# A change to a kernel

A Trainium2 kernel in Tile. Each change is traced through the code before it is run; then its result is given, and at the end why.

## The inputs

From the reference program:

~~~python
kernel_name = 'mk_macaron_d1_jaxref_r4_7f045b'
~~~

The reference program's inputs, by name, type and shape:

~~~text
L0_attn_hidden: float32 [8, 1024, 256]
L0_attn_Wk: float32 [64, 256]
L0_attn_Wv: float32 [64, 256]
L0_attn_Wq: float32 [64, 256]
L0_attn_Wo: float32 [256, 64]
L0_attn_ckw: float32 [64, 4]
L0_attn_ckb: float32 [64]
L0_attn_cvw: float32 [64, 4]
L0_attn_cvb: float32 [64]
L0_attn_cqw: float32 [64, 4]
L0_attn_cqb: float32 [64]
L0_attn_mW1: float32 [64, 64]
L0_attn_mW2: float32 [64, 64]
L0_attn_aW: float32 [64, 256]
L0_attn_ab: float32 [64]
L0_attn_eW: float32 [64, 256]
L0_attn_eb: float32 [64]
L0_attn_tW: float32 [64, 256]
L0_attn_tb: float32 [64]
L0_attn_norm_g: float32 [256]
L0_attn_gW: float32 [256, 256]
L0_attn_gb: float32 [256]
L0_ffn_gate_w: float32 [256, 8]
L0_ffn_w1: float32 [8, 256, 1024]
L0_ffn_w2: float32 [8, 1024, 256]
~~~

## The kernel

This version passes the check below. Parts that the changes do not touch are left out, as marked.

~~~python
import re
from contextlib import ExitStack
from types import SimpleNamespace
import concourse.bass as bass
import concourse.tile as tile
from concourse import mybir
from concourse.masks import make_identity, make_upper_triangular
from concourse._compat import with_exitstack
F32 = mybir.dt.float32
I32 = mybir.dt.int32
AF = mybir.ActivationFunctionType
ALU = mybir.AluOpType
AX = mybir.AxisListType
PSUM = bass.MemoryType.PSUM
DRAM = bass.MemoryType.DRAM
P = 128
B, S, H = 8, 1024, 256
NT = B * S
NI = NT // P
D = 64
NC = S // P
NP = 4
E, F, CAP = 8, 1024, 320
NS = 3
FC = F // P
LN_EPS = 1e-5
EPS = 1e-6
class Shared:
    def __init__(self, ctx, tc, gate_w):
        self.tc, self.nc = tc, tc.nc
        nc = self.nc
        self.engines = {e.engine for e in (nc.tensor, nc.vector, nc.scalar, nc.gpsimd)}
        cp = ctx.enter_context(tc.tile_pool(name="const", bufs=1))
        self.cp = cp
        self.ones = cp.tile([P, P], F32, name="ones")
        nc.gpsimd.memset(self.ones, 1.0)
        self.gw = cp.tile([P, 2, E], F32, name="gw")
        nc.sync.dma_start(self.gw, gate_w.rearrange("(c p) e -> p c e", p=P))
        self.ident = cp.tile([P, P], F32, name="ident")
        make_identity(nc, self.ident)
        self.center(self.gw)
        self.tri = cp.tile([P, P], F32, name="tri")
        make_upper_triangular(nc, self.tri)
        self.ntri = cp.tile([P, P], F32, name="ntri")
        nc.gpsimd.tensor_tensor(self.ntri, self.ones, self.tri, ALU.subtract)
        self.before = cp.tile([P, P], F32, name="before")
        nc.gpsimd.tensor_tensor(self.before, self.tri, self.ident, ALU.subtract)
        nc.gpsimd.memset(self.before[0:D, D:P], 0.0)
        self.nhalf = cp.tile([P, 16], F32, name="nhalf")
        nc.gpsimd.memset(self.nhalf, -0.5)
        self.second = self.Routed(cp, "b", lambda ap: ap.rearrange("p (b c) -> p c b", c=NC))
        self.rank = cp.tile([P, E, 1], F32, name="rank")
        for e in range(E):
            nc.gpsimd.memset(self.rank[:, e, :], float(E - e))
        self.jrow = cp.tile([P, NS * P], F32, name="jrow")
        self.jcol = cp.tile([P, NS], F32, name="jcol")
        exact = dict(allow_small_or_imprecise_dtypes=True)
        nc.gpsimd.iota(self.jrow, pattern=[[1, NS * P]], base=0, channel_multiplier=0, **exact)
        nc.gpsimd.iota(self.jcol, pattern=[[P, NS]], base=0, channel_multiplier=1, **exact)
        nc.gpsimd.tensor_scalar(self.jrow[:, CAP:], self.jrow[:, CAP:], float(-D), None, ALU.add)
        nc.gpsimd.tensor_scalar(self.jcol[D:, 2:3], self.jcol[D:, 2:3], float(-D), None, ALU.add)
        self.rows = cp.tile([P, 2, NS], F32, name="rows")
        nc.gpsimd.memset(self.rows[:, 0, :], 1.0)
        nc.gpsimd.memset(self.rows[:, 0, 2:3], 2.0)
        nc.gpsimd.memset(self.rows[:, 1, :], 0.0)
        nc.gpsimd.memset(self.rows[D:, 1, 2:3], 1.0)
    def idle(self, ps, n):
        for _ in range(n):
            self.nc.tensor.matmul(ps[:, : NS * P], lhsT=self.ident, rhs=self.jrow, start=True, stop=True)
    class Routed:
        def __init__(self, pool, name, by_tile=lambda ap: ap):
            self.dl = pool.tile([P, E, NI], F32, name=f"dl_{name}")
            self.mask = pool.tile([P, E, NI], F32, name=f"mask_{name}")
            self.r16 = pool.tile([P, NI], F32, name=f"r16_{name}")
            self.by_tile = by_tile
# ... lines 76 to 79 left out
    def inv_std(self, t, st, out):
        g, n = self.nc.gpsimd, t.shape[2]
        g.tensor_tensor(t[:, 0], st[:, :, 1], st[:, :, 4], ALU.subtract)
        g.tensor_tensor(t[:, 2], st[:, :, 2], st[:, :, 5], ALU.add)
        g.tensor_tensor(t[:, 0], t[:, 0], t[:, 0], ALU.mult)
        g.tensor_scalar(t[:, 0], t[:, 0], 64.0, H * LN_EPS, ALU.mult, ALU.add)
        g.tensor_tensor(t[:, 0], t[:, 0], t[:, 2], ALU.add)
        g.tensor_tensor(out, t[:, 0], self.nhalf[:, :n], ALU.pow)
    def center(self, gw):
        nc = self.nc
        self.gwc = self.cp.tile([P, 2, 32], F32, name="gwc")
        nc.gpsimd.memset(self.gwc, 0.0)
        off = self.cp.tile([P, 1, E], F32, name="off")
        with self.tc.tile_pool(name="cn_p", bufs=1, space=PSUM) as pp:
            ps = pp.tile([P, E], F32, name="ps")
            for k in range(2):
                nc.tensor.matmul(ps, lhsT=self.ones, rhs=gw[:, k, :], start=(k == 0), stop=(k == 1))
            nc.vector.tensor_scalar(off[:, 0, :], ps, -16.0 / H, None, ALU.mult)
        nc.vector.scalar_tensor_tensor(
            self.gwc[:, :, :E], gw, 16.0, off.to_broadcast([P, 2, E]), ALU.mult, ALU.add
        )
    def choose(self, pool, dl, mask, ranked=None, cut=lambda ap: ap):
        nc = self.nc
        n = dl.shape[2]
        full = [P, E, n]
# ... lines 105 to 109 left out
        nc.vector.tensor_tensor(dl, dl, top[:, 0:1, :].to_broadcast(full), ALU.subtract)
        nc.vector.scalar_tensor_tensor(
            ranked, dl, -(2.0**-25), self.rank.to_broadcast(full), ALU.is_ge, ALU.mult
        )
        nc.vector.tensor_reduce(top[:, 1, :], by_e(ranked), AX.X, ALU.max)
        first = cut(top[:, 1:2, :])
        nc.vector.tensor_tensor(mask, cut(ranked), first.to_broadcast(list(mask.shape)), ALU.is_equal)
class Slots:
    def __init__(self, sh, pool, bank, dr, routed):
        self.sh, self.pool, self.bank, self.dr, self.routed = sh, pool, bank, dr, routed
        self.get = pool.tile([P, E, NS], I32, name="get")
        self.put = pool.tile([P, E, NS], I32, name="put")
        self.dg = pool.tile([P, E // 2, P + 1], F32, name="dg")
        sh.nc.gpsimd.memset(self.dg[:, :, P : P + 1], float(P))
        prev = pool.tile([P, E, NI], F32, name="prev")
        sh.nc.gpsimd.memset(prev[:, :, 0:1], 0.0)
        sh.nc.vector.tensor_copy(prev[:, :, 1:], routed.mask[:, :, : NI - 1])
        flat = lambda m: m.rearrange("p e i -> p (e i)")
        self.mask, self.prev = flat(routed.mask), flat(prev)
    def exps(self):
        dl = self.routed.dl
        self.sh.nc.scalar.activation(dl, dl, AF.Exp)
    def totals(self):
        self.tot = self.pool.tile([P, 2, NI], F32, name="tot")
        self.sh.nc.vector.tensor_reduce(
            self.tot[:, 0], self.routed.dl.rearrange("p e i -> p i e"), AX.X, ALU.add
        )
    def gates(self):
        nc, routed, tot = self.sh.nc, self.routed, self.tot
        nc.vector.reciprocal(tot[:, 0], tot[:, 0])
        nc.vector.tensor_tensor(routed.by_tile(tot[:, 1]), tot[:, 0], routed.r16, ALU.mult)
# ... lines 141 to 147 stand in the diff
        self.gate = self.dr.tile([NT, 1], F32, name="gate_d")
        nc.sync.dma_start(self.gate.rearrange("(i p) o -> i (p o)", p=P), g)
    def begin(self, q, tag, between=lambda n: None):
        nc, sh, pool = self.sh.nc, self.sh, self.pool
        d_ps = self.bank(tag, "d_ps")
        two = slice(q * P, (q + 1) * P)
        nc.tensor.matmul(d_ps[:, :P], lhsT=self.mask[:, two], rhs=sh.tri, start=True, stop=False)
        nc.tensor.matmul(d_ps[:, :P], lhsT=self.prev[:, two], rhs=sh.ntri, start=False, stop=True)
        dg = self.dg[:, q, :]
        nc.scalar.copy(dg[:, :P], d_ps[:, :P])
        between(1)
        b_ps = self.bank(tag, "b_ps")
        nc.tensor.matmul(b_ps[:, 0:1], lhsT=sh.before, rhs=dg[:, P - 1 : P], start=True, stop=True)
        between(1)
# ... lines 162 to 164 left out
    def counts(self, q):
        nc = self.sh.nc
        self.count = [
            self.bank("t", "r_ps")[:, : NS * (P + 1)].rearrange("p (s r) -> p s r", s=NS)
# ... lines 169 to 180 left out
    def tokens(self, e):
        for _ in self.in_two(e):
            pass
    def in_two(self, e):
        nc, sh, pool = self.sh.nc, self.sh, self.pool
        rv = self.count[e % 2]
        tok = pool.tile([P, NS], F32, tag="tok", name="tok", bufs=2)
        upto = pool.tile([P, NS, P], F32, tag="upto", name="upto", bufs=2)
        for a, b in ((0, 1), (1, NS)) if e == 0 else ((0, NS),):
            t, rows = tok[:, a:b], [P, b - a, P]
            nc.vector.tensor_tensor(
                upto[:, a:b], rv[:, a:b, :P], sh.jcol[:, a:b].unsqueeze(2).to_broadcast(rows), ALU.is_le
            )
            nc.vector.tensor_reduce(t, upto[:, a:b], AX.X, ALU.add)
            yield
            nc.vector.scalar_tensor_tensor(t, t, float(-P), rv[:, a:b, P], ALU.add, ALU.add)
            nc.vector.tensor_scalar(self.get[:, e, a:b], t, float(NT - 1), None, ALU.min)
# ... lines 198 to 227 stand in the diff
    with ExitStack() as st:
        rp = st.enter_context(tc.tile_pool(name=f"{name}_r", bufs=1))
        ep = st.enter_context(tc.tile_pool(name=f"{name}_e", bufs=2))
        pp = st.enter_context(tc.tile_pool(name=f"{name}_p", bufs=2, space=PSUM))
        bank = lambda tag, name: pp.tile([P, 512], F32, tag=tag, name=name)
        slots = Slots(sh, rp, bank, dr, routed)
        dst_h = dst.rearrange("n (h d) -> (n h) d", h=2)
        def gather(e):
            xg = ep.tile([P, NS, H], F32, tag="xg", name="xg", bufs=4)
            for s in range(NS):
                nc.gpsimd.indirect_dma_start(
                    out=xg[:, s, :],
                    out_offset=None,
                    in_=src,
                    in_offset=bass.IndirectOffsetOnAxis(ap=slots.get[:, e, s : s + 1], axis=0),
                )
            return xg
        def gate_of(e):
            gate = ep.tile([P, NS], F32, tag="gate", name="gate", bufs=4)
            for s in range(NS):
                nc.gpsimd.indirect_dma_start(
                    out=gate[:, s : s + 1],
                    out_offset=None,
                    in_=slots.gate,
                    in_offset=bass.IndirectOffsetOnAxis(ap=slots.get[:, e, s : s + 1], axis=0),
                )
            return gate
        def center(xg, some=range(NS), xn=None):
            if xn is None:
                xn = ep.tile([P, NS, H], F32, tag="xn", name="xn")
            for s in some:
                ln = ep.tile([P, 8], F32, tag="ln", name="ln", bufs=4)
                nc.vector.bn_stats(ln[:, :6], xg[:, s, :])
# ... lines 261 to 278 stand in the diff
            nc.vector.tensor_tensor(t[:, 3], v[:, 2], t[:, 2], ALU.subtract)
            return t
        def keep(n):
            if n:
# ... lines 283 to 293 stand in the diff
                )
# ... lines 295 to 323 stand in the diff
            def relu(self, f, a=0):
                h = self.hT[:, f, a:]
                nc.scalar.activation(h, h, AF.Relu, scale=-1.0)
        st.enter_context(tc.manual_schedule(engines=sh.engines))
        keep(idle)
        slots.begin(0, "y", keep)
        slots.exps()
        slots.counts(0)
        rows, gates, xn = [], [], {}
# ... lines 333 to 398 stand in the diff
            py = bank("y", "py")
            xh = ep.tile([P, P], F32, tag="xh", name="xh")
            order = [f for f in range(FC) if f != FC - 2] + [FC - 2]
            for f in order:
                for h in range(2):
                    nc.tensor.matmul(
                        py[h * D : (h + 1) * D, :P],
                        lhsT=hT[:, f, 2 * P :],
                        rhs=b[:, f, h * P : (h + 1) * P],
                        start=(f == order[0]),
                        stop=(f == order[-1]),
                        skip_group_check=True,
                    )
            search(e, 0)
            for h in range(2):
                part = slice(h * D, (h + 1) * D)
# ... lines 415 to 420 stand in the diff
                out_offset=bass.IndirectOffsetOnAxis(ap=slots.put[:, e, 2:3], axis=0),
                in_=xh,
                in_offset=None,
# ... lines 424 to 431 stand in the diff
                    nc.tensor.matmul(
                        py[:, :H],
                        lhsT=hT[:, f, s * P : (s + 1) * P],
                        rhs=b[:, f, :],
                        start=(f == 0),
                        stop=(f == FC - 1),
                    )
# ... lines 439 to 446 stand in the diff
                    in_=xo[:, s, :],
                    in_offset=None,
                    bounds_check=NT - 1,
                    oob_is_err=False,
                )
def first_router(sh, rp, pool, src, routed):
    nc, tc = sh.nc, sh.tc
    G, T = 4, 4
    n = G * T
    s_v = src.rearrange("(i p) d -> p i d", p=P)
    with ExitStack() as st:
        pp = st.enter_context(tc.tile_pool(name="fr_p", bufs=4, space=PSUM))
        rows = []
        for i in range(0, NI, n):
            xt = rp.tile([P, n, H], F32, tag="xt", name="xt", bufs=NI // n)
            for g in range(G):
                nc.sync.dma_start(xt[:, g * T : (g + 1) * T, :], s_v[:, i + g * T : i + (g + 1) * T, :])
            rows.append(xt)
        for i in range(0, NI, n):
            xt = rows[i // n]
            for h in range(2):
# ... lines 468 to 470 left out
                for j in range(n // 2):
                    nc.vector.bn_stats(s6[:, j, :], xt[:, h * n // 2 + j, :])
# ... lines 473 to 475 left out
            for g in range(G):
                xT = pool.tile([P, 2, T * P], F32, tag="xT", name="xT", bufs=6)
                for c in range(2):
                    pt = pp.tile([P, T * P], F32, tag="t", name="pt")
                    for t in range(T):
                        nc.tensor.transpose(
                            pt[:, t * P : (t + 1) * P], xt[:, g * T + t, c * P : (c + 1) * P], sh.ident
                        )
                    nc.scalar.copy(xT[:, c, :], pt)
                xTs.append(xT)
            for c in range(2):
                for g in range(G):
# ... lines 488 to 496 left out
            nc.scalar.copy(lt, pl)
            pb = pp.tile([P, T * P], F32, tag="b", name="pb", bufs=2)
            for t in range(T):
                nc.tensor.transpose(pb[:, t * P : (t + 1) * P], lt[:, t * P : (t + 1) * P], sh.ident)
            for g in range(G):
                tiles = slice(i + g * T, i + (g + 1) * T)
                nc.vector.tensor_tensor(
                    routed.dl[:, :, tiles],
                    pb.rearrange("p (t g e) -> p g e t", t=T, g=G)[:, g, :E, :],
                    routed.r16[:, tiles].unsqueeze(1).to_broadcast([P, E, T]),
# ... lines 507 to 510 left out
    return rows
def copied(sh, rows, i, dst):
    n = NI // len(rows)
    d_v = dst.rearrange("(i p) d -> p i d", p=P)
    for g in range(0, n, 4):
        sh.nc.sync.dma_start(d_v[:, i * n + g : i * n + g + 4, :], rows[i][:, g : g + 4, :])
class Memory:
    def __init__(self, ctx, sh, i, x1, x2, out):
        self.sh, self.nc = sh, sh.nc
# ... lines 520 to 523 left out
        self.pool = ctx.enter_context(tc.tile_pool(name="at", bufs=2))
        self.outs = ctx.enter_context(tc.tile_pool(name="at_o", bufs=2))
        self.psum = ctx.enter_context(tc.tile_pool(name="at_p", bufs=2, space=PSUM))
        self.dram = ctx.enter_context(tc.tile_pool(name="at_d", bufs=2, space=DRAM))
# ... lines 528 to 531 left out
        def twice(name, cols, srcs):
            t = cp.tile([P, len(srcs), cols], F32, name=name)
            for r in range(2):
                for n, src in enumerate(srcs):
# ... lines 536 to 541 left out
        nc.sync.dma_start(self.w3[:, :, 3 * D : 4 * D], w_gt[:, :, H:])
        nc.sync.dma_start(self.w3[:, :, 4 * D :], w_in[:, :, 4 * D :])
        self.wg = const("wg", [P, 2, H], w_gt[:, :, 0:H])
        bg = const("bg", [P, 1, H], i["b_gt"][:, 0:H].partition_broadcast(P))
        self.bt = twice("bt", 1, [i["b_gt"][:, H:].rearrange("o d -> d o")])[:, 0, :]
        self.cw = twice("cw", 5, [i["conv"][0:D, 0, :], i["conv"][D:P, 0, :], i["conv"][0:D, 1, :]])
        self.bae = const("bae", [P, 1], i["b_ae"])
        ng = const("ng", [P, 1, H], i["norm_g"].partition_broadcast(P).unsqueeze(1))
        for w, n in ((self.w3, 6 * D), (self.wg, H)):
            ps = self.bank("pre", 2)
            for k in range(2):
                nc.tensor.matmul(ps[:, :n], lhsT=sh.ones, rhs=w[:, k, :], start=(k == 0), stop=(k == 1))
            for k in range(2):
                nc.vector.scalar_tensor_tensor(w[:, k, :], ps[:, :n], -1.0 / H, w[:, k, :], ALU.mult, ALU.add)
        nc.vector.tensor_scalar(self.w3, self.w3, 16.0, None, ALU.mult)
        nc.vector.scalar_tensor_tensor(
            self.wg, self.wg, 16.0, ng.to_broadcast([P, 2, H]), ALU.mult, ALU.mult
        )
        nc.vector.scalar_tensor_tensor(bg, bg, 1.0 / 16.0, ng, ALU.mult, ALU.mult)
        nc.vector.tensor_tensor(self.wg, self.wg, bg.to_broadcast([P, 2, H]), ALU.add)
        self.wo = twice("wo", H, [i["w_o"]])[:, 0, :]
# ... lines 563 to 575 left out
        nc.vector.tensor_copy(self.diag, sh.ident.unsqueeze(1).to_broadcast([P, B, P]))
# ... lines 577 to 579 left out
        st, n2 = self.new_state(), self.new_n2()
        nc.gpsimd.memset(st[:, :, :, 1], 0.0)
        for layer in range(2):
            nc.vector.tensor_copy(st[:, :, layer, 0, :], mw[:, layer : layer + 1, :].to_broadcast([P, NP, D]))
        nc.vector.tensor_copy(n2, mw[:, 2:3, :].to_broadcast([P, NP, D]))
        self.u = [SimpleNamespace(xt={}, kv={}, xr={}, gate={}, xo={}, lo={}, ms={}, rs={}, po={}, lo16={}, xrT={}) for _ in range(NC)]
        self.u[0].st, self.u[0].n2 = st, n2
        self.half = [slice(D * r, D * (r + 1)) for r in range(2)]
    def new_state(self):
        return self.pool.tile([P, NP, 2, 2, D], F32, tag="st", name="st")
    def new_n2(self):
        return self.pool.tile([P, NP, D], F32, tag="n2", name="n2")
    def bank(self, tag, bufs):
        return self.psum.tile([P, 512], F32, tag=tag, name=tag, bufs=bufs)
    def pre(self):
        return self.bank("pre", 2)
    def tail(self):
        return self.bank("tail", 2)
    def one(self):
        return self.bank("core1", 2)
# ... lines 600 to 609 left out
    def inv_std(self, st, n, tag):
        t = self.new(f"{tag}_t", (P, 4, n))
        g = self.nc.gpsimd
        g.tensor_tensor(t[:, 0], st[:, :, 1], st[:, :, 4], ALU.subtract)
        g.tensor_tensor(t[:, 1], st[:, :, 1], st[:, :, 4], ALU.add)
        g.tensor_tensor(t[:, 2], st[:, :, 2], st[:, :, 5], ALU.add)
        g.tensor_tensor(t[:, 0], t[:, 0], t[:, 0], ALU.mult)
        g.tensor_scalar(t[:, 0], t[:, 0], 64.0, H * LN_EPS, ALU.mult, ALU.add)
        g.tensor_tensor(t[:, 0], t[:, 0], t[:, 2], ALU.add)
        g.tensor_tensor(t[:, 3], t[:, 0], self.sh.nhalf[:, :n], ALU.pow)
        return t[:, 3], t[:, 1]
    def load(self, c, u, h):
        u.xt[h] = self.new("xt", (P, NP, H), bufs=3)
        self.nc.scalar.dma_start(u.xt[h], self.x1[c, :, NP * h : NP * (h + 1), :])
    def lx(self, c, u, n):
        self.once(u, "lx", lambda: self.new("lx_st", (P, B, 6)))
        for j in (2 * n, 2 * n + 1):
            self.nc.vector.bn_stats(u.lx[:, j, :], u.xt[j // NP][:, j % NP, :])
    def norm(self, c, u, _):
        u.r16, sums = self.inv_std(u.lx, B, "lx")
        u.nm = self.new("ln_nm", (P, B))
        g = self.nc.gpsimd
        g.tensor_scalar(u.nm, sums, -0.5, None, ALU.mult)
        g.tensor_tensor(u.nm, u.nm, u.r16, ALU.mult)
        g.tensor_scalar(u.nm, u.nm, 1.0 / 16.0, None, ALU.add)
    def xn(self, c, u, n):
        for j in (2 * n, 2 * n + 1):
            x = u.xt[j // NP][:, j % NP, :]
            self.nc.scalar.activation(x, x, AF.Identity, bias=u.nm[:, j : j + 1], scale=u.r16[:, j : j + 1])
    def turn(self, c, u, n):
        h, k = n // 2, n % 2
        self.once(u, "xT", lambda: self.new("xT", (P, 2, B * P)))
        ps = self.pre()
        for j in range(NP):
            self.nc.tensor.transpose(
                ps[:, j * P : (j + 1) * P], u.xt[h][:, j, k * P : (k + 1) * P], self.sh.ident
            )
        yield
        self.nc.scalar.copy(u.xT[:, k, h * 512 : (h + 1) * 512], ps)
    def ae(self, c, u, h):
        self.once(u, "sig", lambda: self.new("sig", (P, 2, 512), bufs=1))
        ps = self.pre()
        for k in range(2):
            self.nc.tensor.matmul(
                ps,
                lhsT=self.w3[:, k, 4 * D : 6 * D],
                rhs=u.xT[:, k, h * 512 : (h + 1) * 512],
# ... lines 657 to 678 left out
    def scan(self, out, m, x, at):
        self.nc.vector.tensor_tensor_scan(out, m, x, at, ALU.mult, ALU.add)
# ... lines 681 to 687 left out
    def spread(self, c, u, _):
        nc, new = self.nc, self.new
        kept = self.dram.tile([B, 5, P], F32, tag="kept", name="kept")
        nc.sync.dma_start(kept, u.few)
        u.a, u.eta = new("a", (P, B, P), bufs=1), new("eta", (P, B, P), bufs=1)
        for t, n in ((u.eta, 4), (u.a, 3)):
            nc.sync.dma_start(t, kept[:, n, :].partition_broadcast(P))
        u.ab, u.last = new("ab", (P, 2, NP, P)), new("last", (P, NP, 1))
        for r in range(2):
            of = kept.rearrange("(p r) n t -> r n p t", r=2)[r]
            for n in range(2):
                nc.sync.dma_start(u.ab[self.half[r], n], of[n].partition_broadcast(D))
            nc.sync.dma_start(u.last[self.half[r]], of[2][:, P - 1 : P].partition_broadcast(D))
# ... lines 701 to 707 left out
    def ends(self, c, u, _):
        u.ends = self.new("ends", (P, 3, B))
        self.nc.gpsimd.memset(u.ends[:, 0], 1.0)
        for n, t in enumerate((u.ct, u.eta)):
            self.nc.gpsimd.tensor_copy(u.ends[:, 1 + n], t[:, :, P - 1])
    def project(self, u, f):
        ps = self.pre()
        for k in range(2):
            for r in range(2):
                self.nc.tensor.matmul(
                    ps[self.half[r], :],
                    lhsT=self.w3[:, k, f * D : (f + 1) * D],
                    rhs=u.xT[:, k].rearrange("h (p r t) -> h p r t", p=NP, r=2)[:, :, r, :],
# ... lines 721 to 733 left out
    def kept(self, c, u, _):
        u.past = self.new("past", (P, 3, NP, 3))
        self.nc.gpsimd.tensor_copy(u.past, u.raws[:, :, :, P:])
    def proj(self, c, u, f):
        ps = self.project(u, f).rearrange("p (b t) -> p b t", b=NP)
        yield
        self.nc.scalar.copy(self.raw(u)[:, f, :, 3:], ps)
# ... lines 741 to 743 left out
    def tap(self, c, u, n):
        f, j = n // 3, n % 3
        self.nc.vector.scalar_tensor_tensor(
            u.kv[f], u.raws[:, f, :, j : j + P], self.cw[:, f, j : j + 1], u.kv[f], ALU.mult, ALU.add
# ... lines 748 to 760 left out
    def thm(self, c, u, _):
# ... lines 762 to 768 left out
        self.nc.scalar.copy(u.th, ps[:, 0:B])
    def rows(self, c, u, f):
# ... lines 771 to 807 left out
    def by_width(self, src, name):
        ps = self.one()
        v = src.rearrange("s (p r) d -> s p (r d)", r=2)
        for p in range(NP):
            self.nc.tensor.transpose(ps[:, p * P : (p + 1) * P], v[:, p], self.sh.ident)
        t = self.new(name, (P, NP, P), bufs=1)
        yield
        self.nc.scalar.copy(t, ps.rearrange("d (p s) -> d p s", p=NP))
        return t
    def zk(self, c, u, _):
        u.ehd = self.new("ehd", (P, 3, B, D), bufs=1)
        u.e, u.hk, u.dz = u.ehd[:, 0], u.ehd[:, 1], u.ehd[:, 2]
        zk = self.by_row(u.kv[0], u.st[:, :, 0, 0, :])
# ... lines 821 to 825 left out
    def ds(self, c, u, _):
        u.ds = self.new("ds", (P, B, D), bufs=1)
        self.nc.vector.scalar_tensor_tensor(u.ds, u.sg, -1.0, u.hk, ALU.add, ALU.mult)
        yield
        self.nc.gpsimd.tensor_tensor(u.ds, u.sg, u.ds, ALU.subtract)
    def pred(self, c, u, _):
        u.hkT = yield from self.by_width(u.hk, "hkT")
        yield
        pred = self.by_row(u.hkT, u.st[:, :, 1, 0, :])
# ... lines 835 to 842 left out
    def sq(self, c, u, n):
# ... lines 844 to 847 left out
        self.nc.vector.tensor_reduce(u.nr[:, n], sq, AX.X, ALU.add)
# ... lines 849 to 851 left out
    def clip(self, c, u, _):
        nc, n1 = self.nc, u.n1
        nc.vector.tensor_tensor(n1[:, 1], u.nr[:, 2], u.kn, ALU.mult)
        nc.vector.tensor_tensor(n1[:, 0], n1[:, 0], n1[:, 1], ALU.add)
# ... lines 856 to 861 left out
        nc.vector.tensor_tensor(u.c3, u.ends, cl.unsqueeze(1).to_broadcast([P, 3, B]), ALU.mult)
    def gc(self, c, u, layer):
        self.once(u, "gc", lambda: self.new("gc", (P, 2, B, 3, D), bufs=1))
        g = (u.dz, u.e)[layer]
        self.nc.vector.tensor_tensor(
            u.gc[:, layer],
            g.unsqueeze(2).to_broadcast([P, B, 3, D]),
            u.c3.rearrange("s n j -> s j n").unsqueeze(3).to_broadcast([P, B, 3, D]),
            ALU.mult,
        )
    def old(self, c, u, n):
        if c + 1 == NC:
            return
        g, st = self.nc.gpsimd, u.st
        at = lambda ap: ap.unsqueeze(3).to_broadcast([P, NP, 2, D])
        self.once(u, "go", lambda: self.new("go", (P, NP, 2, 2, D), bufs=1))
        if n == 0:
            g.tensor_tensor(u.go[:, :, :, 0], st[:, :, :, 0], at(u.ab[:, 0, :, P - 1 : P]), ALU.mult)
        if n == 1:
            g.tensor_tensor(u.go[:, :, :, 1], st[:, :, :, 1], at(u.ab[:, 1, :, P - 1 : P]), ALU.mult)
        if n == 2:
            g.tensor_tensor(u.go[:, :, :, 0], u.go[:, :, :, 0], u.go[:, :, :, 1], ALU.add)
        if n == 3:
            g.tensor_tensor(u.go[:, :, :, 1], st[:, :, :, 1], at(u.last), ALU.mult)
# ... lines 886 to 897 left out
    def state(self, c, u, _):
        if c + 1 == NC:
            return
        st = self.u[c + 1].st = self.new_state()
        flat = lambda ap: ap.rearrange("d p l n o -> d (p l n o)")
        self.nc.vector.tensor_tensor(flat(st), u.ps_w.rearrange("d k x -> d (k x)"), flat(u.go), ALU.add)
    def by_out(self, c, u, _):
# ... lines 905 to 907 left out
        for p in range(NP):
            for r in range(2):
                part = self.half[r]
                self.nc.tensor.matmul(
                    pn[part, p * D : (p + 1) * D],
                    lhsT=nx.st[part, p, 1, 0, :],
                    rhs=self.sh.ident[part, part],
# ... lines 915 to 919 left out
        self.nc.scalar.copy(nx.n2, pn[:, : NP * D].rearrange("d (p o) -> d p o", p=NP))
    def read(self, ps, u, layer, x):
        for n in range(2):
            for p in range(NP):
                for r in range(2):
                    part = self.half[r]
                    self.nc.tensor.matmul(
                        ps[part, p * P : (p + 1) * P],
                        lhsT=u.st[part, p, layer, n, :],
# ... lines 929 to 933 left out
    def read_new(self, ps, u, layer, weights):
        for p in range(NP):
            for r in range(2):
                j = 2 * p + r
                self.nc.tensor.matmul(
                    ps[self.half[r], p * P : (p + 1) * P],
                    lhsT=u.gc[:, layer, j, 0, :],
                    rhs=weights[:, j, :],
# ... lines 942 to 975 left out
    def rts(self, c, u, _):
# ... lines 977 to 979 left out
        self.nc.scalar.copy(u.rts, r)
    def xr(self, c, u, h):
        u.xr[h] = self.new("xr", (P, NP, H))
        self.nc.scalar.dma_start(u.xr[h], self.x1[c, :, NP * h : NP * (h + 1), :])
    def gate(self, c, u, n):
        u.gate[n] = self.new("gate", (P, 2, H), bufs=4)
        ps = self.pre()
        for q in range(2):
            j = 2 * n + q
            for k in range(2):
                self.nc.tensor.matmul(
                    ps[:, q * H : (q + 1) * H],
                    lhsT=u.xT[:, k, j * P : (j + 1) * P],
# ... lines 993 to 997 left out
        self.nc.scalar.copy(u.gate[n], ps.rearrange("p (n d) -> p n d", n=2))
    def wide(self, c, u, h):
        u.po[h] = [self.tail() for r in range(2)]
        for q in range(2):
            for r in range(2):
                part = self.half[r]
                self.nc.tensor.matmul(
                    u.po[h][r][:, q * H : (q + 1) * H], lhsT=u.rts[part, 2 * h + q, :], rhs=self.wo[part], start=True, stop=True
# ... lines 1006 to 1008 left out
        for j in range(NP):
            osq = self.new("osq", (P, H), bufs=1)
            self.nc.scalar.activation(osq, self.out_of(u, h, j), AF.Square, scale=1.0 / 16.0, accum_out=u.ms[h][:, j : j + 1])
    def out_of(self, u, h, j):
        return u.po[h][j % 2][:, j // 2 * H : (j // 2 + 1) * H]
    def rms(self, c, u, h):
        u.rs[h] = self.new("rs", (P, NP))
        self.nc.gpsimd.tensor_scalar(u.ms[h], u.ms[h], EPS, None, ALU.add)
        self.nc.gpsimd.tensor_tensor(u.rs[h], u.ms[h], self.sh.nhalf[:, :NP], ALU.pow)
    def xo(self, c, u, n):
        h, q = n // 2, n % 2
        if h not in u.xo:
            u.xo[h] = self.outs.tile([P, NP, H], F32, tag="xo", name="xo")
# ... lines 1022 to 1025 left out
    def add(self, c, u, n):
        h, two = n // 2, slice(2 * (n % 2), 2 * (n % 2) + 2)
        self.nc.gpsimd.tensor_tensor(u.xo[h][:, two], u.xo[h][:, two], u.xr[h][:, two], ALU.add)
# ... lines 1029 to 1041 left out
    def std(self, c, u, h):
        t = self.new("lo_t", (P, 3, NP))
        u.lo16[h] = self.sh.second.r16[:, c * B + NP * h : c * B + NP * (h + 1)]
        self.sh.inv_std(t, u.lo[h], u.lo16[h])
    def back_turn(self, c, u, n):
# ... lines 1047 to 1050 left out
        for j in range(NP):
            self.nc.tensor.transpose(ps[:, j * P : (j + 1) * P], u.xo[h][:, j, k * P : (k + 1) * P], self.sh.ident)
        yield
        self.nc.scalar.copy(u.xrT[h][:, k, :], ps)
    def logits(self, c, u, h):
# ... lines 1056 to 1068 left out
        self.nc.scalar.copy(lt, ps[:, :P])
        yield
        pb = self.tail()
        self.nc.tensor.transpose(pb[:, :P], lt, self.sh.ident)
        yield
        i = c * B + NP * h
        self.nc.vector.tensor_tensor(
            self.sh.second.dl[:, :, i : i + NP],
            pb[:, :P].rearrange("p (j e) -> p e j", j=NP)[:, :E, :],
            u.lo16[h].unsqueeze(1).to_broadcast([P, E, NP]),
            ALU.mult,
        )
    def choose(self, c, u, last):
        if c + 1 < NC:
            return
        second, n = self.sh.second, c * B
        mask = second.mask.rearrange("p e (b c) -> p e c b", c=NC)
        if last:
            self.sh.choose(self.pool, second.dl[:, :, n:], mask[:, :, c, :])
        else:
            scratch = self.new("xrT", (P, 2, 512), bufs=1).rearrange("p k x -> p (k x)")
            self.sh.choose(
                self.outs,
                second.dl[:, :, :n],
                mask[:, :, :c, :],
                scratch[:, : E * n].rearrange("p (e i) -> p e i", e=E),
# ... lines 1095 to 1105 left out
back_turn2-2 back_turn2-2 spread tap7 back_turn3-2 rts-1 back_turn3-2 rts-1 ds pred std1-2 tap8
logits1-2 rows0 logits1-2 by_out-1 kept lt logits1-2 ksq sq1 logits1-2 choose1-2 thm pred thm wide0-1 back
past+1 xn1+1 ds by_out-1 abq1 back qk wide0-1 ct back mq0 xn2+1 gate0-1 sq1 store0-2
"""
def attention(sh, i, x1, x2, out):
# ... lines 1111 to 1114 left out
    with ExitStack() as st:
        mem = Memory(st, sh, i, x1, x2, out)
        begun = {}
        st.enter_context(tc.manual_schedule(engines=sh.engines))
        for turn in range(-max(offs), NC - min(offs)):
            for name, n, off in order:
                c = turn + off
                if not 0 <= c < NC:
                    continue
                key = name, n, c
                if key in begun:
                    next(begun[key], None)
                    continue
                g = getattr(mem, name)(c, mem.u[c], n)
                if g is not None:
                    begun[key] = g
                    next(g, None)
@with_exitstack
def macaron(ctx, tc, i, out):
    sh = Shared(ctx, tc, i["gate_w"])
# ... lines 1135 to 1157 stand in the diff
    a = {k.split("_", 2)[2]: np.asarray(v) for k, v in inp.items()}
    cat = np.concatenate
    col = lambda x: x.reshape(-1, 1)
    o = {k: a[k] for k in ("hidden", "gate_w", "w1", "w2")}
    o["w_kv_qq_ae"] = cat([a[k].T for k in ("Wk", "Wv", "Wq", "Wq", "aW", "eW")], 1)
    o["w_gt"] = cat([a["gW"].T, a["tW"].T], 1)
    o["b_gt"] = cat([a["gb"], a["tb"]])[None]
    kv = cat([cat([a["ckw"], col(a["ckb"])], 1), cat([a["cvw"], col(a["cvb"])], 1)], 0)
    qq = cat([cat([a["cqw"], col(a["cqb"])], 1)] * 2, 0)
    o["conv"] = np.stack([kv, qq], 1)
    o["b_ae"] = col(cat([a["ab"], a["eb"]]))
# ... lines 1169 to 1171 left out
    return {f"{k}_in": np.ascontiguousarray(v) for k, v in o.items()}
def build(arrays):
    import concourse.bacc as bacc
    nc = bacc.Bacc("TRN2", target_bir_lowering=False, num_devices=1)
    ins = {
        k[: -len("_in")]: nc.dram_tensor(k, v.shape, mybir.dt.from_np(v.dtype), kind="ExternalInput").ap()
        for k, v in arrays.items()
    }
    out = nc.dram_tensor("out", (NT, H), F32, kind="ExternalOutput").ap()
# ... lines 1181 to 1183 left out
def kernel(**inputs):
# ... lines 1185 to 1188 left out
    return r.results[0]["out"].reshape(B, S, H)
~~~

## The check

Each version is built for the chip and then run in the instruction-level simulator with its race detector on. The run must end, and the outputs must be finite and agree with the reference within bounds. A version can fail by a data race, a semaphore race, a deadlock, NaN or inf, wrong values, a read of memory that it has not written, or a refusal by the build. The simulator fills memory that was never written with NaN and refuses most reads of bytes that still belong to an earlier tile. Tile gives a tile its slot at its first write; tiles of one tag take their slots in the order in which the code first writes them, while other ready work may be reordered; a deadlock over slots is found when the kernel is built. The race detector takes semaphore waits and drains, with what follows from them, as order. Queue order serves between TensorE's matmuls and transposes, except in the row-tile case below; on another engine it does not order a compute instruction's write after an earlier compute instruction's read, whatever the distance. It also counts as data races, when nothing orders them, two engines on one PSUM bank and 32-partition quadrant, reads included; two matmuls from different row tiles of one tiling mode into one bank and quadrant; and two Pool instructions in which different Q7 cores both read or both write the same 16 partitions, the cores being counted from each operand's start partition. A wait on an engine's compute instruction covers its earlier compute instructions. Most reads of SBUF or PSUM bytes last written under another tensor's name are refused, padding included.

## Change 1, to the kernel above

~~~diff
--- before.py
+++ after.py
@@ -141,7 +141,7 @@
         self.by_row = tot[:, 1]
     def spread(self):
         nc = self.sh.nc
-        t_ps = self.bank("t", "t_ps")
+        t_ps = self.bank("x", "t_ps")
         nc.tensor.transpose(t_ps[:NI, :P], self.by_row, self.sh.ident)
         g = self.pool.tile([NI, P], F32, name="gates")
         nc.scalar.activation(g, t_ps[:NI, :P], AF.Copy, scale=0.5 * 16.0)
@@ -198,30 +198,38 @@
         nc.vector.tensor_tensor(tok, tok, sh.rows[:, 0, :], ALU.mult)
         nc.vector.tensor_tensor(self.put[:, e, :], tok, sh.rows[:, 1, :], ALU.add)
 class Weights:
-    def __init__(self, nc, pool, w1, w2):
-        self.nc, self.pool, self.w1, self.w2, self.at, self.s = nc, pool, w1, w2, {}, {}
-    def load(self, e):
-        a = self.pool.tile([P, 2, F], F32, tag="w1", name="w1t")
+    def __init__(self, nc, pool, w1, w2, dr, kept, place=None):
+        self.nc, self.pool, self.w1, self.w2, self.dr, self.kept = nc, pool, w1, w2, dr, kept
+        self.a, self.b, self.s = {}, {}, {}
+        self.place = place or (lambda: pool.tile([P, 2, F], F32, tag="s", name="s"))
+    def first(self, e):
+        a = self.pool.tile([P, 2, F], F32, tag="w1", name="w1t", bufs=3)
         self.nc.sync.dma_start(a, self.w1[e].rearrange("(c p) f -> p c f", p=P))
-        b = self.pool.tile([P, FC, H], F32, tag="w2", name="w2t")
+        v = a.rearrange("p c (g i m) -> p c g i m", i=2, m=P)
+        self.a[e] = [[v[:, c, :, i, :] for c in range(2)] for i in range(2)]
+    def second(self, e):
+        b = self.b[e] = self.pool.tile([P, FC, H], F32, tag="w2", name="w2t")
         self.nc.sync.dma_start(b, self.w2[e].rearrange("(c p) d -> p c d", p=P))
-        self.at[e] = a, b
-    def parts(self, e):
-        v = self.at[e][0].rearrange("p c (g i m) -> p c g i m", i=2, m=P)
-        return [[v[:, c, :, i, :] for c in range(2)] for i in range(2)]
-    def sums(self, e, some):
-        (a11, a12), (a21, a22) = self.parts(e)
-        if e not in self.s:
-            self.s[e] = self.pool.tile([P, 4, FC // 2, P], F32, tag="s", name="s")
-        s = self.s[e]
-        for n in some:
-            x, y, op = (
+    def sums(self, e):
+        s = self.s[e] = self.place().rearrange("p a b -> p (a b)")[:, : 2 * F].rearrange(
+            "p (n g m) -> p n g m", n=4, m=P
+        )
+        if e in self.kept:
+            self.nc.sync.dma_start(s, self.kept[e])
+            return
+        (a11, a12), (a21, a22) = self.a[e]
+        for n, (x, y, op) in enumerate(
+            (
                 (a21, a22, ALU.add),
                 (s[:, 0], a11, ALU.subtract),
                 (a11, a21, ALU.subtract),
                 (a12, s[:, 1], ALU.subtract),
-            )[n]
+            )
+        ):
             self.nc.gpsimd.tensor_tensor(s[:, n], x, y, op)
+    def keep(self, e):
+        self.kept[e] = self.dr.tile([P, 4, FC // 2, P], F32, name=f"sums{e}")
+        self.nc.sync.dma_start(self.kept[e], self.s[e])
 def experts(sh, routed, src, dst, weights, dr, name, idle=0):
     nc, tc = sh.nc, sh.tc
     HC = CAP // 2
@@ -261,18 +269,20 @@
                 nc.vector.bn_aggr(ln[:, 6:], ln[:, :6])
                 nc.scalar.activation(xn[:, s, :], xg[:, s, :], AF.Identity, bias=ln[:, 6:7], scale=-1.0)
             return xn
-        def turn(xn, c, xT, between=lambda n: None):
-            pt = bank("t", "pt")
+        def turn(xn, halves, xT, tag="t", between=lambda n: None):
+            pts = {c: bank(tag, "pt") for c in halves}
             for s in range(NS):
                 m = min(P, CAP - s * P)
-                nc.tensor.transpose(
-                    pt[:, s * P : s * P + m], xn[:m, s, c * P : (c + 1) * P], sh.ident[:m, :m]
-                )
+                for c, pt in pts.items():
+                    nc.tensor.transpose(
+                        pt[:, s * P : s * P + m], xn[:m, s, c * P : (c + 1) * P], sh.ident[:m, :m]
+                    )
                 if s < NS - 1:
                     between(1)
-            nc.scalar.copy(xT[:, c, :], pt[:, :CAP])
+            for c, pt in pts.items():
+                nc.scalar.copy(xT[:, c, :], pt[:, :CAP])
         def row_sums(xT):
-            t = ep.tile([P, 4, HC], F32, tag="xs", name="xs")
+            t = ep.tile([P, 4, HC], F32, tag="xs", name="xs", bufs=1)
             v = xT.rearrange("p c (j n) -> p (c j) n", j=2)
             nc.vector.tensor_tensor(t[:, 0:2], v[:, 1:4:2], v[:, 0:2], ALU.subtract)
             nc.vector.tensor_tensor(t[:, 2], v[:, 3], t[:, 0], ALU.subtract)
@@ -283,11 +293,11 @@
                 sh.idle(bank("y", "idle"), n)
         class First:
             def __init__(self, e, xT, t):
-                self.a, self.s = weights.parts(e), weights.s[e]
+                self.a, self.s = weights.a[e], weights.s[e]
                 self.b = xT.rearrange("p c (j n) -> p c j n", j=2)
                 self.t = t
                 self.hT = ep.tile([P, FC, CAP], F32, tag="hT", name="hT")
-                self.x, self.z, self.u = {}, {}, {}
+                self.x, self.z, self.u, self.v = {}, {}, {}, {}
             def product(self, out, a, g, b, start=True, stop=True):
                 nc.tensor.matmul(
                     out, lhsT=a[:, g, :], rhs=b, start=start, stop=stop, skip_group_check=True
@@ -295,29 +305,32 @@
             def one(self, g):
                 x = self.x[g] = bank("x", "x")
                 self.product(x[:, :HC], self.s[:, 1], g, self.t[:, 2])
+                p6 = ep.tile([P, HC], F32, tag="p6", name="p6")
+                nc.scalar.copy(p6, x[:, :HC])
                 self.product(x[:, HC : 2 * HC], self.a[0][0], g, self.b[:, 0, 0], stop=False)
                 u = self.u[g] = ep.tile([P, HC], F32, tag="u", name="u", bufs=3)
-                p6 = ep.tile([P, HC], F32, tag="p6", name="p6")
-                nc.scalar.copy(p6, x[:, :HC])
                 nc.vector.tensor_tensor(u, x[:, HC : 2 * HC], p6, ALU.add)
             def two(self, g):
                 z = self.z[g] = bank("z", "z")
                 self.product(z[:, :HC], self.s[:, 2], g, self.t[:, 1])
+                v = self.v[g] = ep.tile([P, 1, HC], F32, tag="v", name="v")
+                nc.vector.tensor_tensor(v[:, 0], z[:, :HC], self.u[g], ALU.add)
+            def three(self, g):
+                z = self.z[g]
                 self.product(z[:, HC : 2 * HC], self.a[1][1], g, self.t[:, 3])
                 self.product(z[:, 2 * HC : 3 * HC], self.s[:, 0], g, self.t[:, 0], stop=False)
-                v = ep.tile([P, 1, HC], F32, tag="v", name="v")
-                nc.vector.tensor_tensor(v[:, 0], z[:, :HC], self.u[g], ALU.add)
+            def four(self, g):
                 nc.vector.tensor_tensor(
                     self.hT[:, 2 * g + 1, :].rearrange("p (j n) -> p j n", j=2),
-                    z[:, HC : 3 * HC].rearrange("p (j n) -> p j n", j=2),
-                    v.to_broadcast([P, 2, HC]),
+                    self.z[g][:, HC : 3 * HC].rearrange("p (j n) -> p j n", j=2),
+                    self.v[g].to_broadcast([P, 2, HC]),
                     ALU.add,
                 )
-            def three(self, g):
+            def five(self, g):
                 x = self.x[g]
                 self.product(x[:, HC : 2 * HC], self.a[0][1], g, self.b[:, 1, 0], start=False)
                 nc.scalar.activation(self.hT[:, 2 * g, :HC], x[:, HC : 2 * HC], AF.Relu, scale=-1.0)
-            def four(self, g):
+            def six(self, g):
                 z = self.z[g]
                 self.product(z[:, 2 * HC : 3 * HC], self.s[:, 3], g, self.b[:, 1, 1], start=False)
                 nc.vector.tensor_tensor(self.hT[:, 2 * g, HC:], z[:, 2 * HC : 3 * HC], self.u[g], ALU.add)
@@ -333,66 +346,75 @@
         for e in range(2):
             slots.tokens(e)
             rows.append(gather(e))
-        weights.sums(0, range(4))
+        if 0 not in weights.s:
+            weights.sums(0)
         slots.begin(1, "y")
         slots.totals()
+        keep(4)
         slots.counts(1)
         slots.tokens(2)
-        keep(13)
-        third = slots.in_two(3)
+        keep(5)
         xn[0] = center(rows[0], (0,))
         slots.gates()
-        center(rows[0], (1,), xn[0])
-        next(third)
-        center(rows[0], (2,), xn[0])
-        next(third, None)
+        center(rows[0], (1, 2), xn[0])
         rows.append(gather(2))
+        slots.spread()
+        if 0 not in weights.kept:
+            weights.keep(0)
         xT = ep.tile([P, 2, CAP], F32, tag="xT", name="xT")
-        for c in range(2):
-            turn(xn[0], c, xT, keep)
+        turn(xn[0], range(2), xT, "z", keep)
         t = row_sums(xT)
-        slots.spread()
+        slots.tokens(3)
         xn[1] = center(rows[1])
-        gates = [gate_of(0), gate_of(1)]
+        gates = [gate_of(0)]
         searches = {
             (0, 0): lambda: slots.begin(2, "t"),
             (1, 0): lambda: slots.counts(2),
-            (1, 1): lambda: (slots.tokens(4), slots.tokens(5)),
+            (1, 1): lambda: slots.tokens(4),
+            (1, 2): lambda: slots.tokens(5),
             (2, 0): lambda: slots.begin(3, "t"),
             (3, 0): lambda: slots.counts(3),
-            (3, 1): lambda: (slots.tokens(6), slots.tokens(7)),
+            (3, 1): lambda: slots.tokens(6),
+            (3, 2): lambda: slots.tokens(7),
         }
         search = lambda *at: searches.get(at, lambda: None)()
         for e in range(E):
-            xg, b = rows[e], weights.at[e][1]
-            if 0 < e < E - 2:
-                rows.append(gather(e + 2))
-            if 0 < e < E - 1:
+            xg, b = rows[e], weights.b[e]
+            if e + 1 < E:
+                made = e + 1 not in weights.kept
+                if made or e > 0:
+                    weights.sums(e + 1)
+                if made:
+                    weights.keep(e + 1)
+                if e > 0:
+                    weights.second(e + 1)
+                if e + 2 < E:
+                    weights.first(e + 2)
                 gates.append(gate_of(e + 1))
-                weights.load(e + 1)
-            first, hT = First(e, xT, t), None
-            hT = first.hT
-            G = FC // 2
+            first = First(e, xT, t)
+            hT, G = first.hT, FC // 2
             for g in range(G):
                 first.one(g)
                 if g > 0:
-                    first.three(g - 1)
+                    first.five(g - 1)
                 first.two(g)
+                first.three(g)
                 if g > 0:
-                    first.four(g - 1)
+                    first.six(g - 1)
+                first.four(g)
+                if g > 0:
                     first.relu(2 * g - 1)
                     first.relu(2 * g - 2, HC)
             if e + 1 < E:
                 xT = ep.tile([P, 2, CAP], F32, tag="xT", name="xT")
-                turn(xn[e + 1], 0, xT)
-            first.three(G - 1)
+                turn(xn[e + 1], (0,), xT)
+            first.five(G - 1)
             first.relu(2 * G - 1)
             if e + 1 < E:
-                turn(xn[e + 1], 1, xT)
-            first.four(G - 1)
+                turn(xn[e + 1], (1,), xT)
+            first.six(G - 1)
             first.relu(2 * G - 2, HC)
             if e + 1 < E:
-                weights.sums(e + 1, (0, 1))
                 t = row_sums(xT)
             gate = gates[e]
             xo = ep.tile([P, 2, H], F32, tag="xo", name="xo")
@@ -415,6 +437,8 @@
                 nc.vector.scalar_tensor_tensor(
                     xh[part], py[part, :P], gate[part, 2:3], xg[part, 2, h * P : (h + 1) * P], ALU.mult, ALU.add
                 )
+            if e + 2 < E:
+                xn[e + 2] = center(rows[e + 2])
             search(e, 1)
             nc.gpsimd.indirect_dma_start(
                 out=dst_h,
@@ -424,8 +448,8 @@
                 bounds_check=2 * NT - 1,
                 oob_is_err=False,
             )
-            if e + 1 < E:
-                weights.sums(e + 1, (2, 3))
+            if e + 3 < E:
+                rows.append(gather(e + 3))
             for s in range(2):
                 py = bank("y", "py")
                 for f in range(FC):
@@ -439,8 +463,8 @@
                 nc.vector.scalar_tensor_tensor(
                     xo[:, s, :], py[:, :H], gate[:, s : s + 1], xg[:, s, :], ALU.mult, ALU.add
                 )
-                if s == 0 and e + 2 < E:
-                    xn[e + 2] = center(rows[e + 2])
+                if s == 0:
+                    search(e, 2)
                 nc.gpsimd.indirect_dma_start(
                     out=dst,
                     out_offset=bass.IndirectOffsetOnAxis(ap=slots.put[:, e, s : s + 1], axis=0),
@@ -1135,23 +1159,28 @@
     dr = ctx.enter_context(tc.tile_pool(name="dram", bufs=1, space=DRAM))
     x1 = dr.tile([NT, H], F32, name="x1")
     x0 = i["hidden"].rearrange("b s d -> (b s) d")
+    kept = {}
     with ExitStack() as st:
         rp = st.enter_context(tc.tile_pool(name="rows", bufs=1))
-        weights = Weights(tc.nc, st.enter_context(tc.tile_pool(name="f1_w", bufs=2)), i["w1"], i["w2"])
+        place = lambda: rp.tile([P, NI // 4, H], F32, tag="xt", name="s", bufs=4)
+        weights = Weights(tc.nc, st.enter_context(tc.tile_pool(name="f1_w", bufs=2)), i["w1"], i["w2"], dr, kept, place)
         routed = sh.Routed(rp, "a")
         with tc.tile_pool(name="fr", bufs=2) as pool:
             rows = first_router(sh, rp, pool, x0, routed)
         for k in range(2):
-            weights.load(k)
+            weights.first(k)
+            weights.second(k)
             copied(sh, rows, 2 * k, x1)
             copied(sh, rows, 2 * k + 1, x1)
         experts(sh, routed, x0, x1, weights, dr, "f1")
     x2 = dr.tile([NT, H], F32, name="x2")
     attention(sh, i, x1, x2, out)
     with ExitStack() as st:
-        weights = Weights(tc.nc, st.enter_context(tc.tile_pool(name="f2_w", bufs=2)), i["w1"], i["w2"])
-        weights.load(0)
-        weights.load(1)
+        weights = Weights(tc.nc, st.enter_context(tc.tile_pool(name="f2_w", bufs=2)), i["w1"], i["w2"], dr, kept)
+        for k in range(2):
+            weights.sums(k)
+            weights.first(k)
+            weights.second(k)
         experts(sh, sh.second, x2, out, weights, dr, "f2", idle=4)
 def _laid_out(inp):
     import numpy as np
~~~

### Trace

1. The diff, hunk by hunk.
- `spread`: the PSUM tag of `t_ps` goes from "t" to "x".
- `Weights`: `load` is split into `first` (w1, bufs=3) and `second` (w2, bufs=2). `sums` writes a placed tile or loads a DRAM copy; `keep` stores that copy as `sums{e}`.
- `turn`: takes halves and a tag. `row_sums`: tag "xs" gets bufs=1.
- `First`: `one`/`two` are reordered, split into `one`..`six`; `v` is held per g.
- Prelude: `spread`, `tokens(3)`, `keep` and `gate_of` move; the first turn uses tag "z".
- Loop: `sums`, `keep`, `second`, `first` and `gate_of` at the top; `center(rows[e + 2])`, `gather(e + 3)` and `search(e, 2)` at new places.
- `macaron`: `kept` is shared; f1 places `s` in tag "xt"; f2 loads `s` from DRAM.

2. PSUM budget: tags t, y, x and z with `bufs=2` take 8 banks, as before. Tag t is the tight one, since `counts` holds two r_ps tiles until both token passes have read them. `counts(0)` takes both slots, and `tokens(0)` and `tokens(1)` free them. `counts(1)` takes both; `tokens(2)` frees the first, and `tokens(3)` now comes only after `turn(xn[0], range(2), xT, "z", keep)` and `row_sums`. Would anything between ask for a t bank? `spread` uses x, the turn uses z, `keep` uses y. None does, so no write waits for a later read. This is why the tag moved.

3. Tag t in the loop. e=0: the two turns take the slots of experts 2 and 3, freed by `tokens(2)` and `tokens(3)`; then `begin(2, "t")`. e=1: two turns, `counts(2)` takes both slots, `tokens(4)` at (1,1) and `tokens(5)` at (1,2). The next t request is the turn of e=2, later. e=3 repeats this with 6 and 7. The python order keeps `self.count` at the right pair. Closed.

4. Tag z in the first turn: `pts` opens two z banks, filled in turn and emptied by `nc.scalar.copy(xT[:, c, :], pt[:, :CAP])`. Each bank sees two K=128 transposes and one K=64. The `keep` between goes to y. The first `two(0)` follows the copies. In y, `keep(4)` after `begin(1, "y")` opens one idle tile, whose slot is that of d_ps, already copied to dg; b_ps keeps the other. Lines 162 to 164 and 169 to 180 are left out, but neither reading conflicts with this.

5. `one(g)`: product 1 into `x[:, :HC]`, then the scalar copy to p6, then product 2 with start into `x[:, HC : 2 * HC]`. Can PE write the bank while ScalarE reads other columns of it? The tile is one tensor, and same-bank pairs of two engines within a tensor are serialized, so product 2 waits for p6. VectorE's read for u follows product 2, so it does not meet the ScalarE read either. The start clears bits over the bank, not data, as the Trainium skill's PSUM page states; columns `:HC` are complete. `five` then adds at `HC:2*HC` with bits set by product 2, no start in that bank between. Closed.

6. `two(g)`/`three(g)`: `z[:, :HC]`, VectorE reads it into v, then starts at `HC:2*HC` and `2*HC:3*HC` (480 of 512 columns). The second start clears bits of the finished middle product only. `four` reads `HC:3*HC` before `six(g)` adds to the last third with its bits set. All z readers are VectorE, so reads do not collide between engines. The values match the old sequence.

7. Rotation at g=0, 1, 2, 3. z[g+1] is opened before `six(g)`, so two are live; z[2] needs z[0], finished by `six(0)` in trip 1. x[2] needs x[0], finished by `five(0)` in trip 1. u has 3 slots, live to `six(g)` one trip later. v is done at `four(g)`. After trip 3, `five(3)` and `six(3)` end them. Every release precedes the new first write in program order, so the manual order makes no cycle.

8. Is bufs=1 on "xs" a deadlock? t(e) is read in `one`, `two`, `three`; the last is `three(3)`. `five` and `six` read `self.b`, i.e. xT, with two slots. `t = row_sums(xT)` follows `six(G - 1)`. Its slot is therefore free from earlier PE work. Closed.

9. w1, three slots: at e=0 a(0), a(1), and `first(2)`. At e=1 `first(3)` takes a(0)'s slot, done in e=0. At e=5 `first(7)` takes a(4)'s. `sums(e+1)` reads a(e+1), loaded a trip before. w2: `second(2)` at e=1 takes b(0)'s slot, done with the py products of e=0; at e=6 `second(8-1)` takes b(5)'s. Closed.

10. f1 `s`: the place is `[P, 16, 256]`, 4096 floats, of which 2·1024 = 2048 are viewed as n=4, g=4, m=128. The xt tag has four slots holding the router rows. s(0) waits for the `copied` DMAs of rows[0], written earlier in the code on sync; s(1) to s(3) likewise. s(4) at e=3 takes s(0)'s slot after its products and its `keep` DMA. Are stale bytes of "xt" read? All four n parts are written, and `keep`, matmuls and s-on-s reads stay inside them. Closed.

11. `kept`: each DRAM tile has its own name in a bufs=1 pool. `twice` in the passing code also makes several differently named tiles under one variable, so name gives the tag. e=0..6 in f1 keep 1..7, the prelude keeps 0: all eight exist. f2 loads 0 and 1, then `sums(e + 1)` for e≥1; at e=1 s(2) takes s(0)'s slot, finished. `made` is false there, so nothing is stored again. The store-to-load order in DRAM is a tracked dependency; the f2 reads are long after.

12. Gathers: prelude has rows 0..2; e=0 gathers 3 with get[3] from `tokens(3)`; e=1 gathers 4 just after `search(1, 1)`; e=2 gathers 5 from (1,2); e=3 gathers 6 after (3,1); e=4 gathers 7 from (3,2). xg has 4 slots: gather(4) at e=1 replaces rows[0], finished in e=0. `center(rows[e + 2])` at e=1 reads rows[3], gathered at e=0; at e=5 rows[7], gathered at e=4. xn[e+2] replaces xn[e], turned in trip e−1 or the prelude. `gate_of(e + 1)` finds get set, and `spread` has set `self.gate`. Closed.

13. Space: f1_w falls from 48 to 40 KiB and f2_w grows from 48 to 56 KiB after attention's pools close, without f1's 64 KiB of rows. Nothing nears the limit in f2. Operands: gpsimd touches SBUF only, and DMAs touch SBUF and DRAM.

14. The riskiest new access is the t bank pair held across the first turn until `tokens(3)`, closed by `turn(xn[0], range(2), xT, "z", keep)` and `self.bank("x", "t_ps")`. Next is the reuse of xt slots by `s`, closed by the `copied` calls before `experts`. No fault is found, so a pass is forecast.

Verdict before the run: it passes the check (chance of passing: 88 in 100).

### Result

The version passed the check.

## Why change 1 passed

A near version deadlocked:

~~~text
DeadlockException: Deadlock detected!
Tile pt_785 (needed by I-787, InstMatmult from kernel.py::277) is waiting for a slot of tag 't' of pool 'f1_p' (bufs=2); all of that tag's slots are held by pt_784, r_ps_729.
Tile w2t_1036 (needed by I-1037, InstDMACopy from kernel.py::212) is waiting for a slot of tag 'w2' of pool 'f1_w' (bufs=2); all of that tag's slots are held by w2t_607, w2t_619.
Tile w1t_1038 (needed by I-1039, InstDMACopy from kernel.py::207) is waiting for a slot of tag 'w1' of pool 'f1_w' (bufs=3); all of that tag's slots are held by w1t_605, w1t_617, w1t_840.
If the tiles on a line above must be live at the same time, raise bufs= for their tag or give some of them another tag.
[cut]
~~~

From that version to this one:

~~~diff
--- before.py
+++ after.py
@@ -142,5 +142,5 @@
     def spread(self):
         nc = self.sh.nc
-        t_ps = self.bank("t", "t_ps")
+        t_ps = self.bank("x", "t_ps")
         nc.tensor.transpose(t_ps[:NI, :P], self.by_row, self.sh.ident)
         g = self.pool.tile([NI, P], F32, name="gates")
@@ -270,6 +270,6 @@
                 nc.scalar.activation(xn[:, s, :], xg[:, s, :], AF.Identity, bias=ln[:, 6:7], scale=-1.0)
             return xn
-        def turn(xn, halves, xT, between=lambda n: None):
-            pts = {c: bank("t", "pt") for c in halves}
+        def turn(xn, halves, xT, tag="t", between=lambda n: None):
+            pts = {c: bank(tag, "pt") for c in halves}
             for s in range(NS):
                 m = min(P, CAP - s * P)
@@ -363,5 +363,5 @@
             weights.keep(0)
         xT = ep.tile([P, 2, CAP], F32, tag="xT", name="xT")
-        turn(xn[0], range(2), xT, keep)
+        turn(xn[0], range(2), xT, "z", keep)
         t = row_sums(xT)
         slots.tokens(3)
~~~

The place most likely to break was PSUM tag "t" around the first turn. `slots.counts(1)` writes two r_ps tiles, filling both slots, and `slots.tokens(2)` releases one. The other stays held until `slots.tokens(3)`, which the code places after the turn and `row_sums`. The turn opens two banks at once through `pts = {c: bank(tag, "pt") for c in halves}` and fills them in alternation, so it needs two slots while "t" has one to give.

The line that keeps this right is `turn(xn[0], range(2), xT, "z", keep)`: tag "z" has two slots and, in the printed code, no other user before `two(0)`.

The near version ran `turn(xn[0], range(2), xT, keep)` with `bank("t", "pt")`. Its message shows the result: pt_785 waits while pt_784 and r_ps_729 hold the slots. r_ps_729 is likely expert 3's, whose reader `slots.tokens(3)` comes after the turn. The w2t_1036 and w1t_1038 waits are likely knock-on effects: `second` and `first` in the e=1 trip need slots freed by e=0 products that follow the blocked turn.

Two things decide it. A slot is freed only after its tile's readers. And under `tc.manual_schedule(engines=sh.engines)`, whose name suggests that each engine keeps the code's order, the VectorE reads in `slots.tokens(3)` come behind those of `row_sums(xT)`, which need the turn. The stated check gives only the order of first writes within a tag; the message agrees with both points.

On a chip. No chip run of this version is shown, and a pass in the simulator leaves that open.

The trace in hindsight. The forecast was right, and step 2 decided it: it places `slots.tokens(3)` after the first turn and finds that no "t" bank is asked for in between; step 4 adds the two "z" banks.

Step 14 is false in "the t bank pair held across the first turn": `slots.tokens(2)` has released one, so one r_ps is held, and the message lists a single r_ps_729. Step 2 had this right. Step 14 also credits `self.bank("x", "t_ps")`, and step 2 explains the tag move without telling the two moves apart; the message does not bear out a need for that one, since it lists no t_ps among the holders: in the near version t_ps could take the one free "t" slot and give it back before the turn.

Step 13's "Nothing nears the limit" rested on no formed total, though 48 to 40 and 48 to 56 KiB recount correctly. Step 4's view of b_ps rests partly on left-out lines.

The pass settles the doubts over xt reuse, `bufs=1` on "xs" and the kept DRAM names for this checker.

To carry over. When a change makes a helper hold two PSUM tiles of one tag at once, count the tag's slots still held at that call by tiles whose last reader comes later in the code; here one remaining r_ps in a two-slot tag was enough to deadlock the build.
